# A change to a kernel

A Trainium2 kernel in raw Bass. Each change is traced through the code before it is run; then its result is given, and at the end why.

## The inputs

From the reference program:

~~~python
kernel_name = 'mk_recurrent_d4_jaxref_r8_7c1c13'
~~~

The reference program's inputs, by name, type and shape:

~~~text
L0_attn_x: float32 [16, 256, 128]
L0_attn_Wq: float32 [128, 128]
L0_attn_bq: float32 [128]
L0_attn_Wk: float32 [128, 128]
L0_attn_bk: float32 [128]
L0_attn_Wv: float32 [128, 128]
L0_attn_bv: float32 [128]
L0_attn_Wo: float32 [128, 128]
L0_attn_bo: float32 [128]
L0_attn_relpos_table: float32 [64, 128]
L0_attn_ln_gamma: float32 [128]
L0_attn_ln_beta: float32 [128]
L0_attn_Wrk: float32 [128, 128]
L0_attn_brk: float32 [128]
L0_attn_Wrq: float32 [128, 128]
L0_attn_brq: float32 [128]
L0_ffn_W_exp: float32 [128, 512]
L0_ffn_b_exp: float32 [512]
L0_ffn_up_weights: float32 [9, 256, 2, 2]
L0_ffn_up_bias: float32 [512]
L0_ffn_down_weights: float32 [9, 256, 2, 2]
L0_ffn_W_con: float32 [512, 128]
L0_ffn_b_con: float32 [128]
L0_ffn_down_bias: float32 [128]
L1_attn_W_q: float32 [128, 128]
L1_attn_W_k: float32 [128, 128]
L1_attn_W_v: float32 [128, 128]
L1_ffn_slot_init: float32 [64, 128]
L1_ffn_w1: float32 [256, 64]
L1_ffn_b1: float32 [64]
L1_ffn_w2: float32 [64, 64]
L1_ffn_b2: float32 [64]
L1_ffn_tau: float32 [1]
L1_ffn_Wih: float32 [384, 128]
L1_ffn_Whh: float32 [384, 128]
L1_ffn_bih: float32 [384]
L1_ffn_bhh: float32 [384]
L1_ffn_wq: float32 [128, 32]
L1_ffn_bq: float32 [32]
L1_ffn_wk: float32 [128, 32]
L1_ffn_bk: float32 [32]
L1_ffn_wv: float32 [128, 128]
L1_ffn_bv: float32 [128]
L1_ffn_ln_g: float32 [128]
L1_ffn_ln_b: float32 [128]
L1_ffn_wvp: float32 [128, 128]
L1_ffn_bvp: float32 [128]
L1_ffn_wo: float32 [128, 128]
L1_ffn_bo: float32 [128]
L2_attn_qkv: float32 [128, 3, 16, 64]
L2_attn_out_w: float32 [16, 64, 128]
L2_attn_rpe_bias: float32 [16, 256]
L2_ffn_wq: float32 [128, 128]
L2_ffn_wk: float32 [128, 128]
L2_ffn_wv: float32 [128, 128]
L2_ffn_wp: float32 [128, 128]
L2_ffn_wo: float32 [128, 128]
L2_ffn_ln1_g: float32 [128]
L2_ffn_ln1_b: float32 [128]
L2_ffn_ln2_g: float32 [128]
L2_ffn_ln2_b: float32 [128]
L2_ffn_sel_w: float32 [128, 32]
L2_ffn_keys: float32 [32, 128, 128]
L2_ffn_values: float32 [32, 128, 128]
L3_attn_ln_g: float32 [128]
L3_attn_ln_b: float32 [128]
L3_attn_f_in_w: float32 [512, 128]
L3_attn_f_conv_w: float32 [256, 4]
L3_attn_f_conv_b: float32 [256]
L3_attn_f_xproj_w: float32 [96, 256]
L3_attn_f_dt_w: float32 [256, 64]
L3_attn_f_dt_b: float32 [256]
L3_attn_f_Alog: float32 [256, 16]
L3_attn_f_D: float32 [256]
L3_attn_f_out_w: float32 [128, 256]
L3_attn_b_in_w: float32 [512, 128]
L3_attn_b_conv_w: float32 [256, 4]
L3_attn_b_conv_b: float32 [256]
L3_attn_b_xproj_w: float32 [96, 256]
L3_attn_b_dt_w: float32 [256, 64]
L3_attn_b_dt_b: float32 [256]
L3_attn_b_Alog: float32 [256, 16]
L3_attn_b_D: float32 [256]
L3_attn_b_out_w: float32 [128, 256]
L3_ffn_router_w: float32 [128, 16]
L3_ffn_router_b: float32 [16]
L3_ffn_w_gate: float32 [16, 128, 176]
L3_ffn_w_up: float32 [16, 128, 176]
L3_ffn_w_down: float32 [16, 176, 128]
L3_ffn_sw_gate: float32 [128, 176]
L3_ffn_sw_up: float32 [128, 176]
L3_ffn_sw_down: float32 [176, 128]
~~~

## The kernel

This version passes the check below. Parts that the changes do not touch are left out, as marked.

~~~python
from contextlib import ExitStack
import numpy as np
import concourse.bass as bass
from concourse import mybir
F32 = mybir.dt.float32
U32 = mybir.dt.uint32
BF16 = mybir.dt.bfloat16
ALU = mybir.AluOpType
ACT = mybir.ActivationFunctionType
AX_X = mybir.AxisListType.X
P = 128
T = 256
NB = 16
H = 16
BANK = 512
LN_EPS = 1e-5
# ... lines 17 to 25 left out
    def sb(self, name, shape, dt=F32):
        return self.ctx.enter_context(self.nc.sbuf_tensor(f"{self.name}_{name}", shape, dt))
    def banks(self, name, n=1):
        return self.ctx.enter_context(self.nc.psum_tensor(f"{self.name}_{name}_psum", [P, n, BANK], F32))
    def sems(self, names):
        got = [self.ctx.enter_context(self.nc.semaphore(f"{self.name}_{n}")) for n in names.split()]
        self.nums += [s.num for s in got]
        return got[0] if len(got) == 1 else got
# ... lines 34 to 39 left out
        self.engine, self.sem, self.n = engine, sem, 0
# ... lines 41 to 73 left out
    W = BANK
    N = x.shape[1] // W
# ... lines 76 to 87 left out
                         + (" " + beside["sems"] if beside else ""))
# ... lines 89 to 269 left out
def l0_attention(nc, c, d, tables, x, x_home, xn, s_out, scratch):
    WIN, HD, NG = 64, 8, 4
    NK = 3 * P
# ... lines 273 to 277 left out
    with Scope(nc, "a0") as s:
# ... lines 279 to 285 left out
        A, B = s.sb("A", [P, NG, 4, NK]), s.sb("B", [P, NG, 4, 320])
# ... lines 287 to 380 left out
        pj = s.banks("project", 1)
# ... lines 382 to 407 left out
        with nc.Block() as block:
# ... lines 409 to 531 left out
            def _(act):
# ... lines 533 to 560 left out
                def exps(k, g):
# ... lines 562 to 566 left out
                    for t in range(2):
                        act.wait_ge(logits, 8 * k + 2 * g + t + 1)
                        nc.scalar.activation(pr[:, k % 2, g, tile[t]], lg[:, k % 2, g, tile[t]], ACT.Exp, scale=-1.0,
                                             bias=nmax[:, k % 2, g, t:t + 1],
# ... lines 571 to 761 left out
def l0_ffn(nc, c, tables, xn, g_out):
# ... lines 763 to 765 left out
    with Scope(nc, "f0m") as s:
# ... lines 767 to 769 left out
        W = BANK
# ... lines 771 to 776 left out
        with nc.Block() as block:
# ... lines 778 to 806 left out
            def _(act):
                act.wait_ge(kept, 1)
                for k in range(NCH):
                    if k >= 2:
                        act.wait_ge(y_mm, k - 1)
                    for f in range(NF):
                        act.wait_ge(up_mm, NF * k + f + 1)
                        nc.scalar.activation(hid[:, k % 2, f, :], hp[:, f, :], ACT.Gelu,
                                             bias=bias_up[:, f:f + 1]).then_inc(acted, 1)
# ... lines 816 to 828 left out
def l2_attention(nc, c, d, vec, loads, ahead, beside, x, xn, s_out, g):
# ... lines 830 to 833 left out
    NK = 3 * P
    NSEQ = xn.shape[1] // T
    with Scope(nc, "a2") as s:
        wqkv = s.sb("wqkv", [P, 3, H * HD])
        wo = s.sb("wo", [P, NP2, P])
        bias = s.sb("bias", [P, H, NK])
# ... lines 840 to 843 left out
        with Scope(nc, "a2t") as t:
# ... lines 845 to 867 left out
            gate_and_norm(nc, c, x, xn, s_out, g, gate=True, again=(g, vec[:, 0:1], vec[:, 1:2]), loads=loads, ahead=ahead,
                          beside={"sems": "rpe_in zeroed padded summed ready rows_out bias_in " + beside["sems"],
# ... lines 870 to 886 left out
        NS = NSEQ * ND
# ... lines 888 to 893 left out
        def beside(p):
# ... lines 895 to 906 left out
        with nc.Block() as block:
            @block.tensor
            def _(pe):
# ... lines 910 to 952 left out
                def weigh(p):
# ... lines 954 to 958 left out
                    for q in range(2):
                        for kt in range(2):
                            for i in range(2):
                                o = ob[HD * i:HD * i + HD, 0, q * T + kt * P:(q + 1) * T]
                                col = HD * (2 * (2 * r + q) + i)
                                ins = nc.tensor.matmul(o, v[:, b % 2, kt, col:col + HD],
                                                       pt[:, (4 * p + 2 * q + i) % NPT, turned[kt]], start=kt == 0, stop=kt == 1,
                                                       skip_group_check=True)
# ... lines 967 to 980 left out
            def _(act):
# ... lines 982 to 993 left out
                def exps(p, i):
# ... lines 995 to 997 left out
                    for t in range(2):
                        q = 2 * i + t
                        act.wait_ge(logits, 8 * p + q + 1)
                        nc.scalar.activation(pr[:, h % NPR, tile[t]], lg[:, h % NL, tile[t]], ACT.Exp, scale=-1.0,
                                             bias=nmax[:, p % NST, q:q + 1],
# ... lines 1003 to 1099 left out
def relative_attention(nc, c, tables, src, xa, out):
# ... lines 1101 to 1104 left out
    with Scope(nc, "r2") as s:
# ... lines 1106 to 1127 left out
        def beside(p):
# ... lines 1129 to 1131 left out
        with nc.Block() as block:
            @block.tensor
            def _(pe):
# ... lines 1135 to 1195 left out
                def add_position(k, i):
                    pe.wait_ge(g_ready, 2 * k + i + 1)
                    for t in range(2):
                        for half in range(2):
                            for a in range(2):
                                r = slice(64 * a, 64 * a + 64)
                                ins = mm(lb[:, 2 * i + a, t * T:(t + 1) * T], g_[r, k % NGB, i, half, t * P:(t + 1) * P],
                                         key_trig[r, half, :], start=False, stop=t == 1 and half == 1, tile_position=(64 * a, 0),
                                         skip_group_check=True)
# ... lines 1205 to 1215 left out
                def weigh(k):
# ... lines 1217 to 1222 left out
                    for kt in range(2):
                        for g in range(4):
                            ins = mm(ob[rows(g), 0, 0:T], v[:, b % 2, 4 * kt + g, 32 * j:32 * j + 32], pt[:, k % 2, g, kt, :],
                                     start=j == 0 and kt == 0, stop=j == 3 and kt == 1, tile_position=(0, 32 * g),
                                     skip_group_check=True)
# ... lines 1228 to 1257 left out
            def _(act):
                def keep(what, b):
# ... lines 1260 to 1264 left out
                    elif what == "v":
# ... lines 1266 to 1268 left out
                        nc.scalar.activation(v[:, b % 2, :, :].rearrange("p a (j e) -> p a j e", e=40)[:, :, :, 0:HD],
                                             zb[:, 1, 0:T].rearrange("p (a j e) -> p a j e", a=8, j=NG),
                                             ACT.Copy).then_inc(v_sb, 1)
                def keep_o(b):
# ... lines 1273 to 1275 left out
                    nc.scalar.activation(o_raw[:], ob[:, 0, 0:T], ACT.Copy).then_inc(o_sb, 1)
                def exps(k, g):
# ... lines 1278 to 1283 left out
                    for t in range(2):
                        nc.scalar.activation(pr[:, k % 2, g, t, :], lb[:, g, t * T:(t + 1) * T], ACT.Exp,
                                             bias=nmax[:, k % 2, g, t:t + 1],
                                             accum_out=sums[:, b % 2, t, h:h + 1]).then_inc(probs, 1)
                def turn(k, g):
# ... lines 1289 to 1291 left out
                    nc.scalar.activation(pt[:, k % 2, g, :, :].rearrange("p k t -> p (k t)"), tb[:, 0, :],
                                         ACT.Copy).then_inc(pt_lo, 1)
# ... lines 1294 to 1399 left out
def relu_experts(nc, c, d, weights, src, x2, out):
    E, TOPK, W = 32, 4, BANK
    NCH, NT = x2.shape[1] // W, W // P
# ... lines 1403 to 1405 left out
    with Scope(nc, "m2") as s:
        gate_rows = nc.dram_tensor("m2_gate_rows", (E, x2.shape[1]), F32).ap()
        spread = s.sb("gate_spread", [P, NG, GE, W])
        sel, rest, gate = (s.sb(n, [P, 2, NT, E]) for n in ("scores", "not_chosen", "gate"))
# ... lines 1410 to 1416 left out
        (sel_mm, scored, topped, top_cut, replaced, marked, gated, gate_mm, gate_kept, rows_out, h_mm, h_gated, o_mm, added,
         *spread_in) = s.sems("sel_mm scored topped top_cut replaced marked gated gate_mm gate_kept rows_out h_mm h_gated o_mm "
# ... lines 1419 to 1421 left out
        with nc.Block() as block:
            @block.tensor
            def _(pe):
                mm = nc.tensor.matmul
                def score(k):
                    if k:
                        pe.wait_ge(scored, k)
                    for t in range(NT):
                        n = k * W + t * P
                        ins = mm(sc[:, 0, t * E:(t + 1) * E], x2[:, n:n + P], selw[:], start=True, stop=True,
                                 skip_group_check=True)
# ... lines 1433 to 1463 left out
            def _(act):
                for k in range(NCH):
# ... lines 1466 to 1473 left out
                    nc.scalar.activation(gate_t[:, k % 2, :], tb[:, 0, 0:P], ACT.Copy).then_inc(gate_kept, 1)
            @block.vector
            def _(dve):
                def choose(k):
# ... lines 1478 to 1489 left out
                    nc.vector.tensor_tensor(gate[:, h, :, :], rest[:, h, :, :], sel[:, h, :, :], ALU.not_equal).then_inc(marked, 1)
                    dve.wait_ge(marked, k + 1)
                    nc.vector.tensor_tensor(gate[:, h, :, :], gate[:, h, :, :], sel[:, h, :, :], ALU.mult).then_inc(gated, 1)
# ... lines 1493 to 1514 left out
            def _(sp):
                def put_rows(k):
                    sp.wait_ge(gate_kept, k + 1)
                    for t in range(NT):
                        n = k * W + t * P
                        sp.dma_start(gate_rows[:, n:n + P], gate_t[E * t:E * (t + 1), k % 2, :]).then_inc(rows_out, 16)
                def spread_gates(g):
# ... lines 1522 to 1526 left out
                    sp.dma_start(spread[:, g % NG, :, :], gate_rows[e:e + GE, cols(k)].unsqueeze(0).broadcast_to(
                        [P, GE, W])).then_inc(spread_in[g % NG], 16)
# ... lines 1529 to 1534 left out
def l3_attention(nc, c, d, router, route, x_res, xn, s_out, spare):
    DI, NS, DR, KC = 256, 16, 64, 4
    NK, TC, W2 = DI // P, T // P, 2 * T
    NPAIR, NLOW = NS // 2, DR + 2 * NS
# ... lines 1539 to 1552 stand in the diff
        E, TOPK, CAP, PER, NT = route.E, route.TOPK, route.CAP, route.PER, route.NT
        rw, rb = s.sb("router_w", [P, E]), s.sb("router_b", [P, E])
# ... lines 1555 to 1561 stand in the diff
                      (w["D"][:], column(d[x + "_D"])), (w["out"][:], d[x + "_out_wT"].rearrange("(c p) k -> p c k", p=P))]
        dA = s.sb("dA", [P, NDA, 2, NK, 2, T])
        def two(name, shape, dt=F32):
            return [s.sb(f"{name}{i}", shape, dt) for i in range(2)]
        dt, dtu = two("dt", [P, NK, W2]), two("dt_u", [P, NK, W2])
        zs = two("silu_z", [P, 2, TC * DI])
        dtuT = two("dt_u_turned", [P, 2, TC, DI])
# ... lines 1569 to 1579 left out
        keep, from_row, dest = s.sb("keep", [P, NT, TOPK]), s.sb("from_row", [P, NT, TOPK]), s.sb("dest", [P, NT, TOPK])
        zero = s.sb("zero", [P, P])
        nowhere_i, nowhere = s.sb("nowhere_i", [P, E, PER], mybir.dt.int32), s.sb("nowhere", [P, E, PER])
        def load_weights(sp, weights_in, *_):
# ... lines 1584 to 1594 stand in the diff
                nc.scalar.activation(w["A"][:], w["A"][:], ACT.Exp).then_inc(A_exp, 1)
        def negate_A(dve, weights_in, A_exp, log_mm):
            dve.wait_ge(A_exp, 2)
            for w in W:
                nc.vector.tensor_scalar(w["A"][:], w["A"][:], -1.0, None, ALU.mult)
            dve.wait_ge(log_mm, 1)
            nc.vector.tensor_tensor(probs, table(rt[:, 0, :]), rb[:].unsqueeze(1).broadcast_to([P, NT, E]), ALU.add)
        def router_logits(pe, k, weights_in, A_exp, log_mm):
            if k == 0:
                pe.wait_ge(weights_in, 16 * len(pairs))
            for n in range(4 * k, 4 * k + 4):
                ins = nc.tensor.matmul(rt[:, 0, n * E:(n + 1) * E], xn[:, n * P:(n + 1) * P], rw[:], start=True, stop=True,
                                       skip_group_check=True)
            if n == NT - 1:
                ins.then_inc(log_mm, 1)
# ... lines 1610 to 1613 left out
            nc.gpsimd.iota(ints[:, E:], pattern=[[P * TOPK, NT], [1, TOPK]], base=E * CAP, channel_multiplier=TOPK)
            for i in range(NDA):
                nc.gpsimd.memset(dA[:, i, :, :, :, 0:1], 0.0)
        with Scope(nc, "a3r") as r:
# ... lines 1618 to 1624 stand in the diff
        u, ud = s.sb("u", [P, NK, W2]), s.sb("u_D", [P, NK, W2])
        ex = s.sb("exp", [P, NK, W2])
        low = s.sb("dt_B_C", [DR + 2 * NS, W2])
        Bt = two("B_turned", [P, NPAIR, 2 * TC, 2])
        diag = s.sb("B_diag", [P, NDIAG, 2 * TC, 2, P])
        h = s.sb("h", [P, NH, 2, T])
        Cs = spare[:, 0:NCS * W2].rearrange("p (r n t) -> p r n t", r=NCS, n=2)
        yzd = s.sb("yz", [P, NK, W2])
        db = s.banks("dBu", 4)
        yT = s.banks("y", 2)
        pj = s.banks("pj", 2)
        NG4 = NT // 4
        FIRST_CLEAR = 8
        (cleared, tokens_lo, tokens_hi, turned_mm, lo_taken, hi_taken, step, exped, picked, count_mm, counted,
         indexed) = s.sems("cleared tokens_lo tokens_hi turned_mm lo_taken hi_taken step exped picked count_mm counted "
                           "indexed")
# ... lines 1641 to 1650 stand in the diff
            return a.rearrange("p (s t) -> p s t", s=2)
        LAST = UNITS * STEPS - 1
        with nc.Block() as block:
            @block.tensor
            def _(pe):
# ... lines 1656 to 1678 stand in the diff
                            to = (q * TC + tc) * P
                            ins = mm(pj[:, k, to:to + P], src, c["ident"][:], start=True, stop=True, is_transpose=True)
                    ins.then_inc(yzd_mm, 1)
                def low_proj(N):
                    if N >= 2:
                        pe.wait_ge(yzd_sb, 2 * (N - 2) + 1)
                    pe.wait_ge(u_act, 2 * N + 2)
                    for k in range(NK):
                        ins = mm(pj[0:DR + 2 * NS, 0, :], W[N % 2]["xp"][:, k, :], u[:, k, :], start=k == 0, stop=k == NK - 1)
# ... lines 1688 to 1696 left out
                def dt_proj(N, k):
# ... lines 1698 to 1701 left out
                    mm(pj[:, k, :], W[N % 2]["dt"][:, k * P:(k + 1) * P], low[0:DR, :], start=True, stop=True).then_inc(dt_mm, 1)
                def out_proj(V):
                    if V + 2 < UNITS:
                        pe.wait_ge(dt_raw, 4 * (V + 2) + 2)
                    pe.wait_ge(yzd_sb, 2 * V + 2)
                    for k in range(NK):
                        ins = mm(pj[:, 0, :], W[V % 2]["out"][:, k, :], yzd[:, k, :], start=k == 0, stop=k == NK - 1)
                    ins.then_inc(out_mm, 1)
                def turn_dtu(N, q):
# ... lines 1711 to 1715 left out
                    for tc in range(TC):
                        for k in range(NK):
                            ins = mm(pj[:, q, tc * DI + k * P:tc * DI + (k + 1) * P],
# ... lines 1719 to 1732 left out
                def drive(g, second):
                    U, j = g // STEPS, g % STEPS
# ... lines 1735 to 1737 left out
                    else:
                        if j == 0:
                            pe.wait_ge(dtuT_sb, 2 * U + 2)
# ... lines 1741 to 1743 left out
                    for tc in range(TC):
                        for half in range(2):
# ... lines 1746 to 1748 left out
                            ins = mm(dst[:, :, tc * P + HALF * half:tc * P + HALF * (half + 1)],
                                     dtuT[U % 2][rows, q, tc, k * P:(k + 1) * P], diag[rows, M % NDIAG, q * TC + tc, :, rows],
                                     start=True, stop=True, tile_position=(HALF * half, 0), skip_group_check=True)
                            if tc == TC - 1:
                                ins.then_inc(dbu_mm if second else half_mm, 1)
                def sum_states(g):
                    U, j = g // STEPS, g % STEPS
                    m, q = j // 2, j % 2
                    if m == 0:
                        if U:
                            pe.wait_ge(gated, 2 * (U - 1) + q + 1)
                        else:
                            pe.wait_ge(counted, 1)
                        pe.wait_ge(ud_sb, 2 * U + 2)
                        for tc in range(TC):
                            for k in range(NK):
                                mm(yT[:, q, tc * DI + k * P:tc * DI + (k + 1) * P],
                                   ud[:, k, q * T + tc * P:q * T + (tc + 1) * P], c["ident"][:], start=tc == k == 0,
                                   stop=False, is_transpose=True, skip_group_check=True)
                    for k in range(NK):
                        pe.wait_ge((hc_dve, hc_pool)[k], g + 1)
                        for n in range(2):
                            for tc in range(TC):
                                ins = mm(yT[:, q, tc * DI + k * P:tc * DI + (k + 1) * P],
                                         h[:, (NK * g + k) % NH, n, tc * P:(tc + 1) * P], c["ident"][:], start=False,
                                         stop=m == NPAIR - 1 and n == 1, is_transpose=True, skip_group_check=True)
# ... lines 1775 to 1784 left out
                    flat = both.rearrange("p t e -> p (t e)")
                    mm(yT[:, 0, :], c["earlier"][:], flat, start=True, stop=True)
                    mm(yT[:, 1, :], c["ones"][:], flat, start=True, stop=True).then_inc(count_mm, 1)
# ... lines 1788 to 1794 stand in the diff
                turn_b(0)
                dt_proj(0, 0)
                dt_proj(0, 1)
# ... lines 1798 to 1804 left out
                for g in range(LAST + 1):
                    U, j = g // STEPS, g % STEPS
                    N, V = U + 1, U - 1
                    drive(g, True)
# ... lines 1809 to 1819 stand in the diff
                        if j in (11, 12):
                            z_proj(N, j - 11)
# ... lines 1822 to 1827 stand in the diff
                        if j == 10:
                            out_proj(V)
                    if g >= LAG:
                        sum_states(g - LAG)
                for g in range(LAST + 1 - LAG, LAST + 1):
                    sum_states(g)
                turn_back(UNITS - 1, 0)
                turn_back(UNITS - 1, 1)
                out_proj(UNITS - 1)
            @block.scalar
            def _(act):
                ac = nc.scalar.activation
                def reverse(N):
# ... lines 1841 to 1851 stand in the diff
                        act.wait_ge(y_mm, (N - 1) * STEPS + 2)
                    ac(ud[:, k, :], u[:, k, :], ACT.Copy, scale=W[N % 2]["D"][:, k:k + 1]).then_inc(ud_sb, 1)
                def silu_z(U):
                    act.wait_ge(z_raw, 2 * U + 2)
                    ac(zs[U % 2][:], zs[U % 2][:], ACT.Silu).then_inc(z_sb, 1)
                def take_turned(V, k):
                    act.wait_ge(yzd_mm, 2 * V + k + 1)
                    if V:
                        act.wait_ge(out_mm, V)
                    src = by_seq(pj[:, k, :])
                    ac(by_seq(yzd[:, k, :]), src[:, :, ::-1] if V % 2 else src, ACT.Copy).then_inc(yzd_sb, 1)
                def take_low(N):
# ... lines 1864 to 1867 left out
                    ac(low[:], pj[0:DR + 2 * NS, 0, :], ACT.Copy).then_inc(low_sb, 1)
                def take_b(N):
                    act.wait_ge(b_mm, N + 1)
                    ac(Bt[N % 2][:].rearrange("p m q n -> p q m n"),
                       pj[:, 1, 0:2 * TC * NLOW].rearrange("p (q e) -> p q e", q=2 * TC)[:, :, DR:DR + NS].rearrange(
                           "p q (m n) -> p q m n", n=2), ACT.Copy).then_inc(b_sb, 1)
                def take_dt(N, k):
# ... lines 1875 to 1879 left out
                    bias = W[N % 2]["dtb"][:, k:k + 1]
                    ac(ex[:, k, :], pj[:, k, :], ACT.Abs, bias=bias).then_inc(dt_raw, 1)
                    ac(dt[N % 2][:, k, :], pj[:, k, :], ACT.Relu, bias=bias).then_inc(dt_raw, 1)
                def log_dt(N):
                    act.wait_ge(dt_raw, 4 * N + 4)
                    ac(ex[:], ex[:], ACT.Exp, scale=-1.0).then_inc(dt_exp, 1)
                    act.wait_ge(dt_exp, N + 1)
                    ac(ex[:], ex[:], ACT.Ln, bias=c["ones"][:, 0:1]).then_inc(dt_log, 1)
                def take_dtu(N, q):
                    act.wait_ge(dtuT_mm, 2 * N + q + 1)
                    ac(dtuT[N % 2][:, q, :, :].rearrange("p c e -> p (c e)"), pj[:, q, :], ACT.Copy).then_inc(dtuT_sb, 1)
                def take_z(N, q):
# ... lines 1892 to 1894 left out
                    ac(zs[N % 2][:, q, :], pj[:, 1 - q, :], ACT.Copy).then_inc(z_raw, 1)
                def decay(M, k):
                    U, m = M // NPAIR, M % NPAIR
                    if m == 0:
                        act.wait_ge(dt_sb, 2 * U + k + 1)
                    if M >= NDA:
                        act.wait_ge(scanned, 4 * (M - NDA + 1))
                    for n in range(2):
                        ins = ac(dA[:, M % NDA, :, k, n, 1:], by_seq(dt[U % 2][:, k, :])[:, :, 1:], ACT.Exp,
                                 scale=W[U % 2]["A"][:, k, 2 * m + n:2 * m + n + 1])
                    ins.then_inc(dA_sb, 1)
                def take_tokens(m):
                    act.wait_ge(turned_mm, m + 1)
                    ac(h[:, m, :, :].rearrange("p n t -> p (n t)"), db[:, m, :], ACT.Copy).then_inc(lo_taken, 1)
                take_tokens(0)
                take_tokens(1)
                act.wait_ge(step, 2)
# ... lines 1912 to 1917 stand in the diff
                take_b(0)
                take_dt(0, 0)
                take_dt(0, 1)
                log_dt(0)
                reverse(1)
# ... lines 1923 to 1928 left out
                times_D(0, 0)
                times_D(0, 1)
# ... lines 1931 to 1933 left out
                for g in range(LAST + 1):
                    U, j = g // STEPS, g % STEPS
                    N, V = U + 1, U - 1
                    if N < UNITS and j == 13:
                        take_dtu(N, 0)
# ... lines 1939 to 1964 stand in the diff
                take_turned(UNITS - 1, 1)
            @block.sync
            def _(sp):
                def store(N):
                    sp.wait_ge(low_sb, N + 1)
                    sp.dma_start(scratch[N % 2].rearrange("q n t -> n q t"), by_seq(low[DR + NS:, :])).then_inc(bc_st, 16)
                    sp.wait_ge(bc_st, 16 * (N + 1))
                def read_c(g):
                    U, m, q = g // STEPS, g % STEPS // 2, g % 2
                    if g >= NCS:
                        sp.wait_ge(hc_dve, g - NCS + 1)
                        sp.wait_ge(hc_pool, g - NCS + 1)
                    rows = scratch[U % 2, q:q + 1, 2 * m:2 * m + 2, :]
                    sp.dma_start(Cs[:, g % NCS, :, :], rows.broadcast_to([P, 2, T])).then_inc(c_rd[g % NCS], 16)
# ... lines 1979 to 1983 left out
                def clear(e):
                    rows = route.slots(route.x_rows, e)
                    sp.dma_start(rows[:, :, 0:P], zero[:].unsqueeze(1).broadcast_to([P, PER, P])).then_inc(cleared, 16)
# ... lines 1987 to 1989 left out
                    sp.dma_start(rows, zero[:].unsqueeze(1).broadcast_to([P, n, P])).then_inc(cleared, 16)
                put_tokens(0)
                store(0)
                for g in range(LAST + 1):
                    U, j = g // STEPS, g % STEPS
# ... lines 1995 to 1999 left out
                    if j == 12 and U + 1 < UNITS:
                        store(U + 1)
                sp.wait_ge(cleared, 16 * 3 * E)
            @block.gpsimd
            def _(pool):
                tt = nc.gpsimd.tensor_tensor
                def spread_diagonal(M):
                    U, m = M // NPAIR, M % NPAIR
                    pool.wait_ge(b_sb, U + 1)
                    if M >= NDIAG:
                        pool.wait_ge(dbu_mm, 4 * (M - NDIAG + 1))
                    src = Bt[U % 2][:, m, :, :].rearrange("p q (n o) -> p (q n) o", o=1)
                    nc.gpsimd.affine_select(out=diag[:, M % NDIAG, :, :, :].rearrange("p q n t -> p (q n) t"),
                                            in_=src.broadcast_to([P, 4 * TC, P]), compare_op=ALU.is_equal, fill=0.0, base=0,
                                            pattern=[[0, 4 * TC], [-1, P]], channel_multiplier=1).then_inc(diag_sb, 1)
                def times_c(g):
                    pool.wait_ge(c_rd[g % NCS], 16 * (g // NCS + 1))
# ... lines 2017 to 2022 stand in the diff
                def times_u(N, k):
                    pool.wait_ge(dt_sb, 2 * N + k + 1)
                    if N == 1 and k == 0:
                        pool.wait_ge(indexed, 1)
                    if N >= 2:
# ... lines 2028 to 2033 stand in the diff
                spread_diagonal(0)
                spread_diagonal(1)
# ... lines 2036 to 2051 stand in the diff
                reduce = nc.vector.tensor_reduce
                link = Link(dve, step)
                def per_tile(v):
                    return v.unsqueeze(2).broadcast_to([P, NT, E])
                def per_expert(v):
                    return v.unsqueeze(1).broadcast_to([P, NT, E])
# ... lines 2058 to 2080 left out
                def place():
                    gate = route.gate
# ... lines 2083 to 2085 left out
                    for k in range(TOPK):
                        link(tt(gate[:, :, k], best[:, k, :], inv[:], ALU.mult))
# ... lines 2088 to 2105 left out
                    link(tt(gate[:], gate[:], keep[:], ALU.mult))
# ... lines 2107 to 2123 left out
                def times_c(g):
                    dve.wait_ge(c_rd[g % NCS], 16 * (g // NCS + 1))
                    dve.wait_ge(scanned, NK * g + 1)
                    r = NK * g % NH
                    tt(h[:, r, :, :], h[:, r, :, :], Cs[:, g % NCS, :, :], ALU.mult).then_inc(hc_dve, 1)
                def gate(V, q):
                    dve.wait_ge(y_mm, V * STEPS + STEPS - 1 + q)
                    dve.wait_ge(z_sb, V + 1)
                    tt(zs[V % 2][:, q, :], yT[:, q, :], zs[V % 2][:, q, :], ALU.mult).then_inc(gated, 1)
                def finish_out(V):
                    dve.wait_ge(out_mm, V + 1)
                    if V % 2:
                        dve.wait_ge(summed, V)
                    tt(s_out[:, cols(V)], (xn, s_out)[V % 2][:, cols(V)], pj[:, 0, :], ALU.add).then_inc(summed, 1)
                pick()
                for m in range(4, NG4):
                    take_tokens(m)
                place()
# ... lines 2142 to 2155 stand in the diff
        s.barrier()
class Route:
    def __init__(self, nc, s, tokens):
# ... lines 2159 to 2162 left out
        self.gate, self.dest_u = s.sb("gate", [P, self.NT, self.TOPK]), s.sb("dest", [P, self.NT, self.TOPK], U32)
# ... lines 2164 to 2173 left out
def l3_ffn(nc, c, d, route, xn, g_out):
    E, TOPK, PER, NT = route.E, route.TOPK, route.PER, route.NT
# ... lines 2176 to 2179 left out
    with Scope(nc, "f3") as s:
# ... lines 2181 to 2190 left out
        tr, gp, upp, op = s.banks("turned", 2), s.banks("gate", 2), s.banks("up", 2), s.banks("o", 2)
        (turn_mm, turn_sb, g_mm, u_mm, silued, hidden, o_mm, o_sb, weighed, combined, back_mm, added, id_made, id_sb, goal_sb, x_in,
         shared_in, loaded) = s.sems(
            "turn_mm turn_sb g_mm u_mm silued hidden o_mm o_sb weighed combined back_mm added id_made id_sb goal_sb x_in "
            "shared_in loaded")
        rows_in = [s.sems(f"rows_in{m}") for m in range(QUADS)]
        y_in = [s.sems(f"y_in{m}") for m in range(QUADS)]
        sent = [s.sems(f"sent{i}") for i in range(NSENT)]
        y_out = [s.sems(f"y_out{i}") for i in range(NX)]
# ... lines 2200 to 2204 left out
        with nc.Block() as block:
# ... lines 2206 to 2275 left out
            def _(act):
                def turn(i):
                    n, q = chunks[i][2], i - NSH
                    act.wait_ge(turn_mm, q + 1)
                    if q >= NXT:
                        act.wait_ge(u_mm, i - NXT + 1)
                    nc.scalar.activation(xeT[:, q % NXT, 0:n * P], tr[:, q % 2, 0:n * P], ACT.Copy).then_inc(turn_sb, 1)
                for i in range(NCH):
# ... lines 2284 to 2291 left out
                    nc.scalar.activation(sg[:, i % NH, :, 0:w], gp[0:FH, i % 2, 0:2 * w].rearrange("p (a t) -> p a t", a=2),
                                         ACT.Silu).then_inc(silued, 1)
                for n in range(NT):
# ... lines 2295 to 2298 left out
                    nc.scalar.activation(acc[:, n % NG, :], two[:, n, 0, 0:P], ACT.Copy,
                                         scale=route.gate[:, n, 0:1]).then_inc(weighed, 1)
# ... lines 2301 to 2322 left out
            def _(dve):
                tt, stt = nc.vector.tensor_tensor, nc.vector.scalar_tensor_tensor
                def hide(i):
                    w = chunks[i][2] * P
                    dve.wait_ge(silued, i + 1)
                    dve.wait_ge(u_mm, i + 1)
# ... lines 2329 to 2413 left out
def l1_layer(nc, c, da, d, x, xn, s_out, g_out):
    SL, DQ = 64, 32
    W2 = 2 * T
# ... lines 2417 to 2420 left out
    with Scope(nc, "l1") as s:
        W = s.sb("W_kqv", [P, 3, P])
# ... lines 2423 to 2458 left out
        gate_and_norm(nc, c, x, xn, s_out, g_out, gate=True, ahead=loads,
                      beside={"sems": "ones_set zeros_set selected", "pool": constants})
        m8 = s.sb("top8", [P, 2, 4, 8])
        ex, rep, sel, am = (s.sb(n, [P, 2, 4, SL]) for n in ("exps", "replaced", "chosen", "alpha_raw"))
# ... lines 2463 to 2476 left out
        LB, A, B = (4, 5), (2, 3), (6, 7)
# ... lines 2478 to 2532 left out
        with nc.Block() as block:
            @block.tensor
            def _(pe):
# ... lines 2536 to 2571 left out
                def gather_slots(p):
                    pe.wait_ge(alphaed, p + 1)
                    pe.wait_ge(xt_sb, p + 1)
                    for t in range(2):
                        for i in range(2):
                            ins = mm(ps[SL * i:SL * (i + 1), B[p // PH], p % PH * P:(p % PH + 1) * P], al[:, p % 3, 2 * t + i, :],
                                     xt[:, p, 2 * i + t, :], start=t == 0, stop=t == 1, tile_position=(0, SL * i),
                                     skip_group_check=True)
# ... lines 2580 to 2761 left out
            def _(act):
# ... lines 2763 to 2791 left out
                def take_qk(H):
                    act.wait_ge(q_mm, H + 1)
                    ac(qS[H][0:DQ, :], ps[0:DQ, A[H], :], ACT.Identity, bias=bqk[:, 0:1],
                       scale=float(DQ) ** -0.5).then_inc(q_sb, 1)
# ... lines 2796 to 2830 left out
                def finish_g(H, grp):
                    act.wait_ge(out_mm, 2 * (2 * H + grp + 1))
                    act.wait_ge(feat_mm, 1)
                    ac(out_pairs(g_out, H, grp, 0), ps[:, OUT[H][grp][0], :].rearrange("p (r n) -> p r n", r=2), ACT.Identity,
                       bias=vec[:, 4:5]).then_inc(g_act, 1)
                def finish_s(p):
                    act.wait_ge(qb_mm, p + 1)
                    act.wait_ge(feat_sb, 1)
                    for i in range(2):
                        n = 2 * p + i
                        ac(s_out[:, n * T:(n + 1) * T], ps[:, p % 2, i * T:(i + 1) * T], ACT.Copy,
                           scale=feat[:, n:n + 1]).then_inc(s_act, 1)
# ... lines 2843 to 2938 left out
            def _(dve):
# ... lines 2940 to 2976 left out
                def scale(H):
# ... lines 2978 to 3122 left out
            {"sems": "filled lower selected", "pool": constants, "vector_last": head_mask})
def third_layer(nc, c, da, d, x, xn, s, g):
    E = 32
    with Scope(nc, "f2") as f:
        vec = f.sb("vectors", [P, 4])
        tables, ahead, beside = relative_tables(f, d)
# ... lines 3129 to 3151 left out
        gate_and_norm(nc, c, x, xn, s, g, gate=True, norm=False, out=out)
# ... lines 3153 to 3169 left out
~~~

## The check

Each version is built for the chip and then run in the instruction-level simulator with its race detector on. The run must end, and the outputs must be finite and agree with the reference within bounds. A version can fail by a data race, a semaphore race, a deadlock, NaN or inf, wrong values, a read of memory that it has not written, or a refusal by the build. The simulator fills memory that was never written with NaN and refuses most reads of bytes that still belong to an earlier tile.

## Change 1, to the kernel above

~~~diff
--- before.py
+++ after.py
@@ -1539,14 +1539,14 @@
     STEPS = 2 * NPAIR
     UNITS = xn.shape[1] // W2 * 2
     NH, NDA, NDIAG, NCS, AHEAD = 8, 4, 3, 6, 3
-    LAG = 2
+    LAG = 3
     DIRS = ("f", "b")
     HALF = P // 2
     normed = s_out
     with Scope(nc, "a3") as s:
         vec = s.sb("vectors", [P, 2])
         scratch = nc.dram_tensor("a3_b_c_rows", (2, 2, NS, T), F32).ap()
-        W = [{"in": s.sb(f"{x}_in", [P, 2 * DI]), "conv": s.sb(f"{x}_conv", [P, KC, DI]), "cb": s.sb(f"{x}_cb", [P, NK]),
+        W = [{"in": s.sb(f"{x}_in", [P, 2 * DI]), "conv": s.sb(f"{x}_conv", [P, NK, KC]), "cb": s.sb(f"{x}_cb", [P, NK]),
               "xp": s.sb(f"{x}_xproj", [P, NK, DR + 2 * NS]), "dt": s.sb(f"{x}_dt", [DR, DI]),
               "dtb": s.sb(f"{x}_dtb", [P, NK]), "A": s.sb(f"{x}_A", [P, NK, NS]), "D": s.sb(f"{x}_D", [P, NK]),
               "out": s.sb(f"{x}_out", [P, NK, P])} for x in DIRS]
@@ -1555,7 +1555,7 @@
         pairs = [(rw[:], router["router_w"]),
                  (rb[:], router["router_b"].rearrange("(a n) -> a n", a=1).broadcast_to([P, E]))]
         for x, w in zip(DIRS, W):
-            pairs += [(w["in"][:], d[x + "_in_wT"]), (w["conv"][:], d[x + "_conv_wT"].rearrange("(o k) e -> o k e", o=1).broadcast_to([P, KC, DI])),
+            pairs += [(w["in"][:], d[x + "_in_wT"]), *((w["conv"][:, k, :], d[x + "_conv_wT"][:, k * P:(k + 1) * P].rearrange("k p -> p k")) for k in range(NK)),
                       (w["cb"][:], column(d[x + "_conv_b"])),
                       (w["xp"][:], d[x + "_xproj_wT"].rearrange("(c p) k -> p c k", p=P)), (w["dt"][:], d[x + "_dt_wT"]),
                       (w["dtb"][:], column(d[x + "_dt_b"])), (w["A"][:], d[x + "_Alog"].rearrange("(c p) k -> p c k", p=P)),
@@ -1584,11 +1584,6 @@
             for dst, src in pairs:
                 sp.dma_start(dst, src, allow_slow_non_contiguous=True).then_inc(weights_in, 16)
             sp.wait_ge(weights_in, 16 * len(pairs))
-        def fold_conv(dve, weights_in, *_):
-            dve.wait_ge(weights_in, 16 * len(pairs))
-            for w in W:
-                for i in range(KC):
-                    nc.vector.tensor_tensor(w["conv"][:, i, :], w["conv"][:, i, :], w["in"][:, 0:DI], ALU.mult)
         def exp_A(act, weights_in, A_exp, *_):
             act.wait_ge(weights_in, 16 * len(pairs))
             for w in W:
@@ -1618,7 +1613,7 @@
             rt = r.banks("router", 2)
             gate_and_norm(nc, c, x_res, xn, s_out, spare, gate=True, again=(normed, vec[:, 0:1], vec[:, 1:2]),
                           loads=[(vec[:, i:i + 1], column(d[v])) for i, v in enumerate(("ln_g", "ln_b"))],
-                          beside={"sems": "weights_in A_exp log_mm", "sync": load_weights, "vector_between": fold_conv,
+                          beside={"sems": "weights_in A_exp log_mm", "sync": load_weights,
                                   "scalar": exp_A, "vector_last": negate_A, "pool": constants, "var": rt,
                                   "tensor": router_logits})
         tx = s.sb("x_reversed", [P, W2])
@@ -1641,10 +1636,10 @@
         c_rd = [s.sems(f"c_rd{i}") for i in range(NCS)]
         (u_mm, z_mm, low_mm, b_mm, dt_mm, dtuT_mm, half_mm, dbu_mm, y_mm, yzd_mm, out_mm, tx_sb, u_act, z_raw, z_sb, low_sb, b_sb,
          dt_raw, dt_exp, dt_log, dtuT_sb, yzd_sb, dA_sb, bc_st, scanned, hc_dve, gated, summed, diag_sb, dt_sb, dtu_sb,
-         hc_pool, ud_sb) = s.sems(
+         hc_pool, ud_sb, u_raw, conv_sb) = s.sems(
             "u_mm z_mm low_mm b_mm dt_mm dtuT_mm half_mm dbu_mm y_mm yzd_mm out_mm tx_sb u_act z_raw z_sb low_sb b_sb "
             "dt_raw dt_exp dt_log dtuT_sb yzd_sb dA_sb bc_st scanned hc_dve gated summed diag_sb dt_sb dtu_sb "
-            "hc_pool ud_sb")
+            "hc_pool ud_sb u_raw conv_sb")
         def cols(U):
             return slice(U // 2 * W2, (U // 2 + 1) * W2)
         def by_seq(a):
@@ -1656,23 +1651,17 @@
                 mm = nc.tensor.matmul
                 def source(N):
                     return (normed[:, cols(N)], tx[:])[N % 2]
-                def u_proj(N, k, taps):
-                    if taps[0] == KC - 1:
-                        if N:
-                            pe.wait_ge(dtuT_sb, 2 * (N - 1) + k + 1)
-                        if k == 0 and N % 2:
-                            pe.wait_ge(tx_sb, N // 2 + 1)
-                    for i in taps:
-                        sh = KC - 1 - i
-                        ins = mm(by_seq(pj[:, k, :])[:, :, sh:], W[N % 2]["conv"][:, i, k * P:(k + 1) * P],
-                                 by_seq(source(N))[:, :, 0:T - sh], start=sh == 0, stop=i == 0, skip_group_check=True)
-                    if taps[-1] == 0:
-                        ins.then_inc(u_mm, 1)
+                def u_in(N, k):
+                    if N:
+                        pe.wait_ge(dtuT_sb, 2 * (N - 1) + k + 1)
+                    if k == 0 and N % 2:
+                        pe.wait_ge(tx_sb, N // 2 + 1)
+                    mm(pj[:, k, :], W[N % 2]["in"][:, k * P:(k + 1) * P], source(N), start=True, stop=True).then_inc(u_mm, 1)
                 def turn_back(V, k):
                     if k == 0:
                         pe.wait_ge(gated, 2 * V + 2)
                         if V + 2 < UNITS:
-                            pe.wait_ge(u_act, 2 * (V + 2) + 2)
+                            pe.wait_ge(u_raw, 4 * (V + 2) + 4)
                     for q in range(2):
                         for tc in range(TC):
                             src = zs[V % 2][:, q, tc * DI + k * P:tc * DI + (k + 1) * P]
@@ -1788,7 +1777,7 @@
                 for m in range(4):
                     turn_tokens(m)
                 for k in range(NK):
-                    u_proj(0, k, (3, 2, 1, 0))
+                    u_in(0, k)
                 for m in range(4, NG4):
                     turn_tokens(m)
                 low_proj(0)
@@ -1809,11 +1798,12 @@
                     if g < LAST:
                         drive(g + 1, False)
                     if N < UNITS:
-                        if j in (0, 1, 2, 3):
-                            u_proj(N, j // 2, ((3, 2), (1, 0))[j % 2])
-                        if j == 6:
+                        if g == 0:
+                            u_in(N, 0)
+                            u_in(N, 1)
+                        if j == 7:
                             low_proj(N)
-                        if j == 7:
+                        if j == 8:
                             turn_b(N)
                         if j in (8, 9):
                             dt_proj(N, j - 8)
@@ -1822,6 +1812,9 @@
                         if j == 13:
                             turn_dtu(N, 0)
                             turn_dtu(N, 1)
+                    if U + 2 < UNITS and j == 14:
+                        u_in(U + 2, 0)
+                        u_in(U + 2, 1)
                     if V >= 0:
                         if j in (5, 6):
                             turn_back(V, j - 5)
@@ -1841,11 +1834,17 @@
                     if N >= 3:
                         act.wait_ge(z_mm, 2 * (N - 2) + 2)
                     ac(by_seq(tx[:]), by_seq(normed[:, cols(N)])[:, :, ::-1], ACT.Copy).then_inc(tx_sb, 1)
-                def silu_u(N, k):
+                def take_u(N, k):
                     act.wait_ge(u_mm, 2 * N + k + 1)
                     if N:
+                        act.wait_ge(dt_sb, 2 * N)
                         act.wait_ge(dtu_sb, 2 * N)
-                    ac(u[:, k, :], pj[:, k, :], ACT.Silu, bias=W[N % 2]["cb"][:, k:k + 1]).then_inc(u_act, 1)
+                        act.wait_ge(ud_sb, 2 * N)
+                    ac(ex[:, k, :], pj[:, k, :], ACT.Copy).then_inc(u_raw, 1)
+                    ac(u[:, k, :], pj[:, k, :], ACT.Copy, scale=W[N % 2]["conv"][:, k, KC - 1:KC]).then_inc(u_raw, 1)
+                def silu_u(N, k):
+                    act.wait_ge(conv_sb, (KC - 1) * (2 * N + k + 1))
+                    ac(u[:, k, :], u[:, k, :], ACT.Silu, bias=W[N % 2]["cb"][:, k:k + 1]).then_inc(u_act, 1)
                 def times_D(N, k):
                     act.wait_ge(u_act, 2 * N + k + 1)
                     if N:
@@ -1912,6 +1911,8 @@
                 ac(probs, probs, ACT.Exp).then_inc(exped, 1)
                 take_tokens(2)
                 take_tokens(3)
+                take_u(0, 0)
+                take_u(0, 1)
                 silu_u(0, 0)
                 silu_u(0, 1)
                 take_low(0)
@@ -1939,26 +1940,32 @@
                         take_dtu(N, 1)
                     if g // 2 + AHEAD < UNITS * NPAIR:
                         decay(g // 2 + AHEAD, j % 2)
-                    if j == 4:
+                    if j == 5:
                         silu_z(U)
                     if N < UNITS:
-                        if j == 4:
+                        if g == 0:
+                            take_u(N, 0)
+                            take_u(N, 1)
+                        if j == 5:
                             silu_u(N, 0)
                             silu_u(N, 1)
-                        if j == 6:
+                        if j == 7:
                             take_low(N)
-                        if j == 7:
+                        if j == 8:
                             take_b(N)
-                        if j in (14, 15):
-                            times_D(N, j - 14)
+                        if j == 10:
+                            times_D(N, 0)
+                            times_D(N, 1)
                         if j in (8, 9):
                             take_dt(N, j - 8)
                         if j == 9:
                             log_dt(N)
                         if j in (11, 12):
                             take_z(N, j - 11)
-                        if j == 15 and U % 2 and U + 2 < UNITS:
-                            reverse(U + 2)
+                    if U % 2 and j == 2 and U + 2 < UNITS:
+                        reverse(U + 2)
+                    if U + 2 < UNITS and j in (14, 15):
+                        take_u(U + 2, j - 14)
                     if V >= 0 and j in (5, 6):
                         take_turned(V, j - 5)
                 take_turned(UNITS - 1, 0)
@@ -2017,6 +2024,15 @@
                     pool.wait_ge(scanned, NK * g + 2)
                     r = (NK * g + 1) % NH
                     tt(h[:, r, :, :], h[:, r, :, :], Cs[:, g % NCS, :, :], ALU.mult).then_inc(hc_pool, 1)
+                def conv(N, k, sh):
+                    if sh == 1:
+                        pool.wait_ge(u_raw, 4 * N + 2 * k + 2)
+                    else:
+                        pool.wait_ge(conv_sb, (KC - 1) * (2 * N + k) + sh - 1)
+                    to = by_seq(u[:, k, :])[:, :, sh:]
+                    nc.gpsimd.scalar_tensor_tensor(out=to, in0=by_seq(ex[:, k, :])[:, :, 0:T - sh],
+                                                   scalar=W[N % 2]["conv"][:, k, KC - 1 - sh:KC - sh], in1=to, op0=ALU.mult,
+                                                   op1=ALU.add).then_inc(conv_sb, 1)
                 def add_log(N, k):
                     pool.wait_ge(dt_log, N + 1)
                     tt(dt[N % 2][:, k, :], dt[N % 2][:, k, :], ex[:, k, :], ALU.add).then_inc(dt_sb, 1)
@@ -2028,6 +2044,9 @@
                         pool.wait_ge(dtuT_mm, 2 * (N - 2) + 2)
                     tt(dtu[N % 2][:, k, :], dt[N % 2][:, k, :], u[:, k, :], ALU.mult).then_inc(dtu_sb, 1)
                 for k in range(NK):
+                    for sh in range(1, KC):
+                        conv(0, k, sh)
+                for k in range(NK):
                     add_log(0, k)
                 for k in range(NK):
                     times_u(0, k)
@@ -2036,16 +2055,21 @@
                 for g in range(LAST + 1):
                     U, j = g // STEPS, g % STEPS
                     M = g // 2 + 2
+                    times_c(g)
                     if j % 2 == 0 and M < UNITS * NPAIR:
                         spread_diagonal(M)
-                    times_c(g)
                     if U + 1 < UNITS:
+                        if g == 0:
+                            conv(1, 0, 1)
+                        if j < 5:
+                            conv(U + 1, (j + 1) // (KC - 1), (j + 1) % (KC - 1) + 1)
                         if j == 9:
                             add_log(U + 1, 0)
                             add_log(U + 1, 1)
-                        if j == 10:
-                            times_u(U + 1, 0)
-                            times_u(U + 1, 1)
+                        if j in (10, 11):
+                            times_u(U + 1, j - 10)
+                    if U + 2 < UNITS and j == 15:
+                        conv(U + 2, 0, 1)
             @block.vector
             def _(dve):
                 tt, ts, stt = nc.vector.tensor_tensor, nc.vector.tensor_scalar, nc.vector.scalar_tensor_tensor
@@ -2142,14 +2166,13 @@
                 for g in range(LAST + 1):
                     U, j = g // STEPS, g % STEPS
                     V = U - 1
+                    if V >= 0 and j in (2, 3):
+                        gate(V, j - 2)
                     scan(g, 0)
                     scan(g, 1)
                     times_c(g)
-                    if V >= 0:
-                        if j in (1, 2):
-                            gate(V, j - 1)
-                        if j == 10:
-                            finish_out(V)
+                    if V >= 0 and j == 11:
+                        finish_out(V)
                 gate(UNITS - 1, 0)
                 gate(UNITS - 1, 1)
                 finish_out(UNITS - 1)
~~~

### Trace

1. The diff in order:
   - `LAG` goes from 2 to 3.
   - `w["conv"]` shrinks to `[P, NK, KC]`, loaded by one DMA per k; `fold_conv` goes.
   - Semaphores `u_raw` and `conv_sb` are new.
   - PE: `u_proj` becomes `u_in` (one matmul per pj bank), run for unit 1 at g=0 and for U+2 at j=14. `turn_back` waits on `u_raw`. `low_proj` moves to j=7, `turn_b` to j=8.
   - ACT: `take_u` is new and `silu_u` works in place on `u`. `silu_z`, `times_D` and `reverse` move.
   - Pool: `conv` is new, `times_c` comes first, `times_u` is split over j=10 and 11.
   - DVE: `gate` moves to j=2,3 ahead of the scan, `finish_out` to j=11.

2. Is the arithmetic still the same? The old tap i had shift `sh = KC - 1 - i` and weight conv[i]·in. Now pj = in·x, `u` starts as pj times column KC-1 (sh=0), and `conv` adds ex shifted by sh times column `KC - 1 - sh:KC - sh`. For sh=1,2,3 these are columns 2,1,0, matching the old i. Each DMA source is (4,128) turned to (128,4), into `w["conv"][:, k, :]` of [128,4]. Channel k·128+p sits on partition p, as in pj[:, k]. `by_seq` keeps a shift inside its own 256-token sequence. The sum is equal.

3. Does dropping `fold_conv` drop a needed wait or key? Its wait was on `weights_in`. The remaining DVE reader, `negate_A`, waits `A_exp` 2, which ACT raises only after `act.wait_ge(weights_in, 16 * len(pairs))`. The new pair count flows through `len(pairs)`. `l1_layer` passes a `beside` with no "vector_between", so the key is optional.

4. Counts on `u_raw`: two per `take_u`, all on ACT, in order (0,0),(0,1),(1,0)... After (N,k) the value is 4N+2k+2, which is the wait of `conv` at sh=1; ex and u of that k are then both written. `conv_sb` gets 3 per (N,k), and sh=2,3 wait 3(2N+k)+sh-1. The Pool calls are (0,·,·) first, then at g=0 (1,0,1) and (1,0,2). Then j=1 gives (0,3), and j=2,3,4 give (1,1),(1,2),(1,3). At j=15 comes (U+2,0,1). For U=1, j=0 continues with (2,0,2). Last: U=13 j=15 starts unit 15, and U=14 finishes it. With 4096 columns there would be 16 units; the guards `U + 2 < UNITS` and `U + 1 < UNITS` agree for any count. `silu_u` waits 3(2N+k+1), exactly the finished chain. Each semaphore has one incrementing engine.

5. Can `take_u(U+2)` at j=14 overwrite u or ex while still in use? Old readers of ex: `add_log(U+1)`, covered by `dt_sb` 2(U+2). Old readers of u: `times_u(U+1)` by `dtu_sb`, `times_D(U+1)` by `ud_sb`, and `low_proj(U+1)` by `take_low` earlier on ACT, since reading that matmul's output needs its completion; that wait is in left-out lines. In the other direction, `take_dt(N)` writes ex with Abs at j=8,9, after ACT passed `silu_u(N,1)`, whose 3(2N+2) proves every conv read of ex is over. Both directions hold.

6. Pool's order between cores: the Trainium skill's GPSIMD page says successive Pool instructions are no barrier across cores. Each conv touches the same partitions and waits on the previous conv's semaphore. The first waits on ACT. In-place `in1=to`, out=to has one identical pattern. All operands are SBUF, the scalar is [P,1] fp32. Whether the Pool builder takes `scalar_tensor_tensor` is not stated; Pool does run two-input elementwise work, and no printed rule forbids this form. A residual risk.

7. pj, a steady unit with N=U+1, V=U-1. u_in(N) filled banks 0,1 in the unit before. `turn_back` at j=5,6 waits `u_raw` 4(V+2)+4 = 4N+4, so both `take_u(N,·)` are done reading. For V=0 that is 12, from take_u(2) at U=0 j=14,15. `low_proj` (bank 0, j=7) waits `yzd_sb` 2V+1 and `u_act` 2N+2. `turn_b` (bank 1, j=8) has its waits left out, but its place after `turn_back` is unchanged. Then dt_proj, out_proj, z_proj, turn_dtu, and `u_in(U+2,k)` at j=14 waits `dtuT_sb` 2(U+1)+k+1, the drain of that bank. For N=1, `low_proj(1)` has no yzd wait, yet `u_act` 4 follows `take_u(1,·)`. At the end, `turn_back(14)` skips the wait; no u_in(16) exists, and PE passed `dtuT_sb` 2U+2 in `drive`. No bank is overwritten early.

8. tx and normed: `reverse(U+2)` at j=2 of odd U waits `z_mm` 2U+2, so z_proj(U) and the earlier u_in(U) have finished reading tx. Its increment for N=3 makes `tx_sb` 2, the value u_in(3) asks. finish_out(2b) overwrites normed's block b only in unit 2b+1, long after reverse(2b+1) in unit 2b-1.

9. LAG=3 and yT. Sum_states(16V+14) runs at PE step 16U+1, (16V+15) at 16U+2. `gate(V,0)` at DVE j=2 waits y_mm 16V+15, `gate(V,1)` at j=3 waits 16V+16. PE reaches both needing scans only of steps already issued (two db banks per step, four in all). PE then writes yT bank 0 at step 3 after gated 2(U-1)+1, bank 1 at step 4 after +2. The h ring holds 8/2 = 4 steps: scan(g) reuses g-4, summed at PE step g-1, after `drive(g, False)`. So PE does not wait on scan(g) before that sum. The scan's own waits are left out. No cycle follows.

10. Other possible cycles. ACT j=5 waits for Pool's j=4 conv, which needs scan(4); its dA (M=2) was issued three pairs ahead, and its h slot at PE step 3. PE j=7 needs u_act from ACT j=5. ACT j=10 `times_D` needs y_mm 16U+2, PE step 4. ACT j=14 needs u_mm from PE j=14, whose dtuT_sb comes from ACT j=13, PE j=13 and Pool j=11. `finish_out` at j=11 needs out_mm from PE j=10, before z_proj(N,1) at PE j=12. `spread_diagonal(M)` after times_c(g) serves step g+4. At start, ACT runs take_u(0) before silu_u(0), Pool's convs come first, and PE's u_in(0) precedes low_proj(0). Each chain runs backward in time.

11. Space: conv drops from 4096 to 32 bytes per partition per direction, so the scope shrinks. Two more semaphores are minor. Reads before writes: ex and u are written by take_u(0) before conv(0) reads them.

12. No fault stands. The riskiest new access is Pool's conv on u and ex between ACT's `take_u` and `silu_u`, ordered by `pool.wait_ge(u_raw, 4 * N + 2 * k + 2)` and `act.wait_ge(conv_sb, (KC - 1) * (2 * N + k + 1))`. What remains is left-out waits and the Pool instruction's acceptance; a pass is expected.

Verdict before the run: it passes the check (chance of passing: 80 in 100).

### Result

The version was refused by the build.

~~~text
ValueError: I-41294: Engine Pool is invalid for TensorScalarPtr instruction. Must be DVE. A scalar_tensor_tensor runs only on the Vector engine (DVE), and the compiler refuses the program. Use nc.vector.scalar_tensor_tensor
  line 2195, in last_layer: l3_attention(nc, c, d_attn, d_ffn, route, x, xn, s, g)
  line 2010, in l3_attention: @block.gpsimd
  line 2048, in _: conv(0, k, sh)
  line 2033, in conv: nc.gpsimd.scalar_tensor_tensor(out=to, in0=by_seq(ex[:, k, :])[:, :, 0:T - sh],
~~~

## Trying a fix

Step 6 of the trace left this open as a residual risk. I-41294 settles it: Pool is invalid for the TensorScalarPtr instruction of `conv(0, k, sh)`, whose body is `nc.gpsimd.scalar_tensor_tensor`. All three call sites share that body. A repair moves `conv` and every call to the Vector block, before `place()` at the start.

~~~diff
--- before.py
+++ after.py
@@ -2025,13 +2025,4 @@
                     r = (NK * g + 1) % NH
                     tt(h[:, r, :, :], h[:, r, :, :], Cs[:, g % NCS, :, :], ALU.mult).then_inc(hc_pool, 1)
-                def conv(N, k, sh):
-                    if sh == 1:
-                        pool.wait_ge(u_raw, 4 * N + 2 * k + 2)
-                    else:
-                        pool.wait_ge(conv_sb, (KC - 1) * (2 * N + k) + sh - 1)
-                    to = by_seq(u[:, k, :])[:, :, sh:]
-                    nc.gpsimd.scalar_tensor_tensor(out=to, in0=by_seq(ex[:, k, :])[:, :, 0:T - sh],
-                                                   scalar=W[N % 2]["conv"][:, k, KC - 1 - sh:KC - sh], in1=to, op0=ALU.mult,
-                                                   op1=ALU.add).then_inc(conv_sb, 1)
                 def add_log(N, k):
                     pool.wait_ge(dt_log, N + 1)
@@ -2044,7 +2035,4 @@
                         pool.wait_ge(dtuT_mm, 2 * (N - 2) + 2)
                     tt(dtu[N % 2][:, k, :], dt[N % 2][:, k, :], u[:, k, :], ALU.mult).then_inc(dtu_sb, 1)
-                for k in range(NK):
-                    for sh in range(1, KC):
-                        conv(0, k, sh)
                 for k in range(NK):
                     add_log(0, k)
@@ -2060,8 +2048,4 @@
                         spread_diagonal(M)
                     if U + 1 < UNITS:
-                        if g == 0:
-                            conv(1, 0, 1)
-                        if j < 5:
-                            conv(U + 1, (j + 1) // (KC - 1), (j + 1) % (KC - 1) + 1)
                         if j == 9:
                             add_log(U + 1, 0)
@@ -2069,6 +2053,4 @@
                         if j in (10, 11):
                             times_u(U + 1, j - 10)
-                    if U + 2 < UNITS and j == 15:
-                        conv(U + 2, 0, 1)
             @block.vector
             def _(dve):
@@ -2151,4 +2133,13 @@
                     r = NK * g % NH
                     tt(h[:, r, :, :], h[:, r, :, :], Cs[:, g % NCS, :, :], ALU.mult).then_inc(hc_dve, 1)
+                def conv(N, k, sh):
+                    if sh == 1:
+                        dve.wait_ge(u_raw, 4 * N + 2 * k + 2)
+                    else:
+                        dve.wait_ge(conv_sb, (KC - 1) * (2 * N + k) + sh - 1)
+                    to = by_seq(u[:, k, :])[:, :, sh:]
+                    nc.vector.scalar_tensor_tensor(out=to, in0=by_seq(ex[:, k, :])[:, :, 0:T - sh],
+                                                   scalar=W[N % 2]["conv"][:, k, KC - 1 - sh:KC - sh], in1=to, op0=ALU.mult,
+                                                   op1=ALU.add).then_inc(conv_sb, 1)
                 def gate(V, q):
                     dve.wait_ge(y_mm, V * STEPS + STEPS - 1 + q)
@@ -2163,4 +2154,7 @@
                 for m in range(4, NG4):
                     take_tokens(m)
+                for k in range(NK):
+                    for sh in range(1, KC):
+                        conv(0, k, sh)
                 place()
                 for g in range(LAST + 1):
@@ -2172,4 +2166,11 @@
                     scan(g, 1)
                     times_c(g)
+                    if U + 1 < UNITS:
+                        if g == 0:
+                            conv(1, 0, 1)
+                        if j < 5:
+                            conv(U + 1, (j + 1) // (KC - 1), (j + 1) % (KC - 1) + 1)
+                    if U + 2 < UNITS and j == 15:
+                        conv(U + 2, 0, 1)
                     if V >= 0 and j == 11:
                         finish_out(V)
~~~

Vector accepts the instruction, and `conv_sb` keeps one incrementing engine and the same counts. The new risk is a cycle, since scans now queue behind `conv`. At g=0 and j=15 its `u_raw` comes from ACT and PE work that needs only scans already issued, and conv(0) precedes `place()`, whose count likely follows `low_proj(0)` on PE. Left-out waits, and faults of the moved ACT and PE steps that the refusal hid, keep some doubt. Chance of passing: 77 in 100.

The patched version passed the check.

The pass confirms that `conv` is accepted on Vector, and the check found no cycle or race; the patched version was not run on a chip. The patch cures the fault for the check. It gives up the convolution on Pool: scans now queue behind it on Vector. "All three call sites" is false: four calls are printed, `conv(0, k, sh)`, `conv(1, 0, 1)`, the one under `if j < 5` and `conv(U + 2, 0, 1)`, and all four were moved. The forecast's order of the count in `place()` after `low_proj(0)` on PE is a guess at left-out lines.

## Why change 1 failed

The deciding rule is one of engine and instruction form: `scalar_tensor_tensor`, the TensorScalarPtr instruction of the message, runs only on the Vector engine. The rule comes from the message, and no wait or count can satisfy it. Before the change the taps were folded into the weights by `nc.vector.tensor_tensor` in `fold_conv` and summed by PE in `u_proj`, so Pool issued no such form.

On a chip. The build refuses this version, so no program exists and nothing reaches a chip.

The trace in hindsight. Step 6 went wrong. It met the deciding question, "Whether the Pool builder takes `scalar_tensor_tensor` is not stated", and answered it with "no printed rule forbids this form": the absence of a rule was weighed as leave to issue it. Two-input elementwise work on Pool was taken to cover an instruction that also carries a per-partition pointer scalar.

The printed code gave a sign. Every Pool compute call shown outside the new `conv` is `tensor_tensor`, `affine_select`, `iota` or `memset`, while the two printed bindings of `scalar_tensor_tensor`, in `l3_attention` and `l3_ffn`, are to `nc.vector`. That is a warning, not a proof.

Step 12's "No fault stands" was false: it named that very instruction's acceptance among what remains and still forecast a pass. The `conv_sb` counts of step 4 recount correctly, at three per (N, k), and the patched version passed with them. The ordering findings of steps 7 to 10 were never run for the refused version. The patched version keeps the schedule of PE and ACT but runs `conv` on Vector, so its pass does not test what those steps say of Pool's `conv`.

To carry over. When a change moves arithmetic onto another engine, check each new instruction form, including a per-partition scalar operand, against what that engine is known to issue. `scalar_tensor_tensor` belongs on Vector. Where no page or passing line shows some other form on the target engine, leave its legality open and lower the forecast.
